# Order of the semaphore waits in the Vector engine's per-tile expert result stage (bias add, gate multiply, hand-over to the scatter-add)

A Trainium2 kernel in raw Bass, reviewed for correctness before it was run.

## The reference

~~~python
import numpy as np
import jax
import jax.numpy as jnp
def _softmax(x, axis=-1):
    return jax.nn.softmax(x, axis=axis)
def _gelu(x):
    return jax.nn.gelu(x, approximate=True)
def _silu(x):
    return jax.nn.silu(x)
def _sigmoid(x):
    return jax.nn.sigmoid(x)
def _layernorm(x, axis=-1, eps=1e-05):
    m = jnp.mean(x, axis=axis, keepdims=True)
    v = jnp.var(x, axis=axis, keepdims=True)
    return (x - m) / jnp.sqrt(v + eps)
def _scatter_add(tgt, idx, src, axis=0):
    return tgt.at[idx].add(src)
def _segment_sum(src, seg, n):
    return jax.ops.segment_sum(src, seg, n)
kernel_name = 'mk_adaln_d1_jaxref_r4_281666'
def setup_inputs(seed: int=0):
    np.random.seed(seed)
    _w = jnp.asarray
    def _L0_attn_setup():
        import jax, jax.numpy as jnp
        import numpy as np
        B, N, C, H, K = (4, 1024, 256, 16, 2)
        D = C // H
        def _kernel(x):
            return jax.nn.silu(x) + 0.5
        key = jax.random.key(seed)
        ks = jax.random.split(key, 8)
        s = 0.02
        x = jax.random.normal(ks[0], (B, N, C), jnp.float32)
        Wq = jax.random.normal(ks[1], (C, C), jnp.float32) * s
        bq = jnp.zeros((C,), jnp.float32)
        Wk = jax.random.normal(ks[2], (K, C, C), jnp.float32) * s
        bk = jnp.zeros((K, C), jnp.float32)
        Wv = jax.random.normal(ks[3], (K, C, C), jnp.float32) * s
        bv = jnp.zeros((K, C), jnp.float32)
        Wo = jax.random.normal(ks[4], (C, C), jnp.float32) * s
        bo = jnp.zeros((C,), jnp.float32)
        ln_g = jnp.ones((C,), jnp.float32)
        ln_b = jnp.zeros((C,), jnp.float32)
        return dict(x=x, Wq=Wq, bq=bq, Wk=Wk, bk=bk, Wv=Wv, bv=bv, Wo=Wo, bo=bo, ln_g=ln_g, ln_b=ln_b)
    _L0_attn_in = _L0_attn_setup()
    def _L0_ffn_setup():
        import jax, jax.numpy as jnp
        import numpy as np
        H = 256
        I = 4 * H
        E = 8
        K = 2
        B, S = (2, 256)
        STD = 0.02 / np.sqrt(H)
        key = jax.random.key(seed)
        ks = jax.random.split(key, 8)
        x = jax.random.normal(ks[0], (B, S, H), dtype=jnp.float32)
        gate_w = jax.random.normal(ks[1], (H, E), dtype=jnp.float32) * STD
        bias = jnp.zeros((E,), dtype=jnp.float32)
        up_w = jax.random.normal(ks[2], (E, H, I), dtype=jnp.float32) * STD
        up_b = jnp.zeros((E, I), dtype=jnp.float32)
        down_w = jax.random.normal(ks[3], (E, I, H), dtype=jnp.float32) * STD
        down_b = jnp.zeros((E, H), dtype=jnp.float32)
        sw_up = jax.random.normal(ks[4], (H, I), dtype=jnp.float32) * STD
        sb_up = jnp.zeros((I,), dtype=jnp.float32)
        sw_down = jax.random.normal(ks[5], (I, H), dtype=jnp.float32) * STD
        sb_down = jnp.zeros((H,), dtype=jnp.float32)
        return {'x': x, 'gate_w': gate_w, 'bias': bias, 'up_w': up_w, 'up_b': up_b, 'down_w': down_w, 'down_b': down_b, 'sw_up': sw_up, 'sb_up': sb_up, 'sw_down': sw_down, 'sb_down': sb_down}
    _L0_ffn_in = _L0_ffn_setup()
    _L0_c = _w((lambda *s: np.random.randn(*s).astype(np.float32) * 0.05)(1, 256))
    _L0_wmod = _w((lambda *s: np.random.randn(*s).astype(np.float32) * 0.05)(256, 6 * 256) * 256 ** (-0.5))
    _d = {'L0_attn_x': _L0_attn_in['x'], 'L0_attn_Wq': _L0_attn_in['Wq'], 'L0_attn_bq': _L0_attn_in['bq'], 'L0_attn_Wk': _L0_attn_in['Wk'], 'L0_attn_bk': _L0_attn_in['bk'], 'L0_attn_Wv': _L0_attn_in['Wv'], 'L0_attn_bv': _L0_attn_in['bv'], 'L0_attn_Wo': _L0_attn_in['Wo'], 'L0_attn_bo': _L0_attn_in['bo'], 'L0_attn_ln_g': _L0_attn_in['ln_g'], 'L0_attn_ln_b': _L0_attn_in['ln_b'], 'L0_ffn_gate_w': _L0_ffn_in['gate_w'], 'L0_ffn_bias': _L0_ffn_in['bias'], 'L0_ffn_up_w': _L0_ffn_in['up_w'], 'L0_ffn_up_b': _L0_ffn_in['up_b'], 'L0_ffn_down_w': _L0_ffn_in['down_w'], 'L0_ffn_down_b': _L0_ffn_in['down_b'], 'L0_ffn_sw_up': _L0_ffn_in['sw_up'], 'L0_ffn_sb_up': _L0_ffn_in['sb_up'], 'L0_ffn_sw_down': _L0_ffn_in['sw_down'], 'L0_ffn_sb_down': _L0_ffn_in['sb_down'], 'L0_c': _L0_c, 'L0_wmod': _L0_wmod}
    _x0 = _d['L0_attn_x']
    _d['L0_attn_x'] = jax.random.normal(jax.random.fold_in(jax.random.key(seed), 1), (1, 4096, 256), dtype=_x0.dtype)
    del _x0
    return _d
def reference(L0_attn_x, L0_attn_Wq, L0_attn_bq, L0_attn_Wk, L0_attn_bk, L0_attn_Wv, L0_attn_bv, L0_attn_Wo, L0_attn_bo, L0_attn_ln_g, L0_attn_ln_b, L0_ffn_gate_w, L0_ffn_bias, L0_ffn_up_w, L0_ffn_up_b, L0_ffn_down_w, L0_ffn_down_b, L0_ffn_sw_up, L0_ffn_sb_up, L0_ffn_sw_down, L0_ffn_sb_down, L0_c, L0_wmod):
    def _L0_attn_ref(x, Wq, bq, Wk, bk, Wv, bv, Wo, bo, ln_g, ln_b):
        import jax, jax.numpy as jnp
        import numpy as np
        B, N, C, H, K = (4, 1024, 256, 16, 2)
        D = C // H
        def _kernel(x):
            return jax.nn.silu(x) + 0.5
        dtype = x.dtype
        Bn, Nn, Cn = x.shape
        q = x + x @ Wq.T + bq
        ks = x[None] + jnp.einsum('bnc,kdc->kbnd', x, Wk) + bk[:, None, None, :]
        vs = x[None] + jnp.einsum('bnc,kdc->kbnd', x, Wv) + bv[:, None, None, :]
        q = q.reshape(Bn, Nn, H, D).transpose(0, 2, 1, 3)
        ks = ks.reshape(K, Bn, Nn, H, D).transpose(0, 1, 3, 2, 4)
        vs = vs.reshape(K, Bn, Nn, H, D).transpose(0, 1, 3, 2, 4)
        q = _kernel(q)
        ks = _kernel(ks)
        q = q / (jnp.linalg.norm(q, axis=-1, keepdims=True) + 1e-06)
        ks = ks / (jnp.linalg.norm(ks, axis=-1, keepdims=True) + 1e-06)
        scale = Nn ** (-0.5)
        ks = ks.astype(jnp.float32) * scale
        vs = vs.astype(jnp.float32) * scale
        states = jnp.einsum('kbhnd,kbhne->kbhde', ks, vs)
        state = jnp.prod(states, axis=0)
        out = jnp.einsum('bhnd,bhde->bhne', q.astype(jnp.float32), state)
        out = out.astype(dtype)
        out = out.transpose(0, 2, 1, 3).reshape(Bn, Nn, Cn)
        mu = out.mean(axis=-1, keepdims=True)
        var = out.var(axis=-1, keepdims=True)
        out = (out - mu) * jax.lax.rsqrt(var + 1e-05) * ln_g + ln_b
        out = out @ Wo.T + bo
        return out
    def _L0_ffn_ref(x, gate_w, bias, up_w, up_b, down_w, down_b, sw_up, sb_up, sw_down, sb_down):
        import jax, jax.numpy as jnp
        import numpy as np
        H = 256
        I = 4 * H
        E = 8
        K = 2
        B, S = (2, 256)
        STD = 0.02 / np.sqrt(H)
        b, s, h = x.shape
        xf = x.reshape(-1, h)
        T = xf.shape[0]
        scores = jax.nn.sigmoid(xf @ gate_w + bias)
        top_scores, top_idx = jax.lax.top_k(scores, K)
        top_scores = top_scores / (jnp.sum(top_scores, axis=-1, keepdims=True) + 1e-06)
        w = jnp.zeros((T, E), dtype=xf.dtype).at[jnp.arange(T)[:, None], top_idx].add(top_scores)
        up = jnp.einsum('th,ehi->tei', xf, up_w) + up_b
        hact = jax.nn.gelu(up, approximate=False)
        eo = jnp.einsum('tei,eih->teh', hact, down_w) + down_b
        combined = jnp.einsum('teh,te->th', eo * 0.1, w)
        shared = (jax.nn.gelu(xf @ sw_up + sb_up, approximate=False) @ sw_down + sb_down) * 0.1
        out = (shared + combined).reshape(b, s, h)
        out = out / (jnp.max(jnp.abs(out), axis=-1, keepdims=True) + 1e-06)
        return out
    x = L0_attn_x
    mod = (_silu(L0_c) @ L0_wmod).reshape(L0_c.shape[0], 6, 1, -1)
    sa, ca, ga, sb, cb, gb = (mod[:, 0], mod[:, 1], mod[:, 2], mod[:, 3], mod[:, 4], mod[:, 5])
    ga = (2 * (ga >= 0) - 1) * jnp.maximum(jnp.abs(ga), 0.25)
    gb = (2 * (gb >= 0) - 1) * jnp.maximum(jnp.abs(gb), 0.25)
    h = _layernorm(x, axis=-1) * (1 + ca) + sa
    x = x + ga * _L0_attn_ref(h, L0_attn_Wq, L0_attn_bq, L0_attn_Wk, L0_attn_bk, L0_attn_Wv, L0_attn_bv, L0_attn_Wo, L0_attn_bo, L0_attn_ln_g, L0_attn_ln_b)
    h = _layernorm(x, axis=-1) * (1 + cb) + sb
    x = x + gb * _L0_ffn_ref(h, L0_ffn_gate_w, L0_ffn_bias, L0_ffn_up_w, L0_ffn_up_b, L0_ffn_down_w, L0_ffn_down_b, L0_ffn_sw_up, L0_ffn_sb_up, L0_ffn_sw_down, L0_ffn_sb_down)
    return x
_drawn_inputs = setup_inputs
def setup_inputs(seed=0):
    import zlib
    import numpy as np
    out = dict(_drawn_inputs(seed))
    spreads = {'L0_attn_bq': (0.0, 2.0),
     'L0_attn_bk': (0.0, 2.0),
     'L0_attn_bv': (0.0, 0.301),
     'L0_attn_bo': (0.0, 0.33),
     'L0_attn_ln_g': (1.0, 0.6),
     'L0_attn_ln_b': (0.0, 0.8),
     'L0_ffn_bias': (0.0, 0.1),
     'L0_ffn_up_b': (0.0, 0.8),
     'L0_ffn_down_b': (0.0, 0.321),
     'L0_ffn_sb_up': (0.0, 0.8),
     'L0_ffn_sb_down': (0.0, 0.1)}
    factors = {'L0_attn_Wq': 9.223,
     'L0_attn_Wk': 8.0,
     'L0_attn_Wv': 8.0,
     'L0_ffn_up_w': 52.034,
     'L0_ffn_down_w': 8.0,
     'L0_ffn_sw_up': 37.449,
     'L0_ffn_sw_down': 8.0}
    for name, (base, spread) in spreads.items():
        noise = np.random.default_rng([zlib.crc32(name.encode()), seed]).standard_normal(out[name].shape)
        drawn = base * np.exp(spread * noise) if base else spread * noise
        out[name] = jnp.asarray(drawn.astype(out[name].dtype))
    for name, factor in factors.items():
        out[name] = (out[name] * factor).astype(out[name].dtype)
    return out
~~~

## The kernel before

This version passed the check below.

Parts that the change does not touch are left out, as marked.

~~~python
from contextlib import ExitStack
import concourse.bass as bass
from concourse import mybir
ALU = mybir.AluOpType
ACT = mybir.ActivationFunctionType
F32 = mybir.dt.float32
F32R = mybir.dt.float32r
BF16 = mybir.dt.bfloat16
U32 = mybir.dt.uint32
I32 = mybir.dt.int32
AX = mybir.AxisListType
P = 128
N, C = 4096, 256
NT = N // P
TG = 4
NG = NT // TG
CK = C // P
HEADS, D = 16, 16
KV = 2
E, TOPK = 8, 2
INNER = 4 * C
MK = INNER // P
TR = 2 * P
REG = N + TR
ET = N * TOPK // TR + E - 1
ETL = ET + 1
META = 16
ROW = C + META
SLOT = 4 * CK * INNER
EPS_LN, EPS = 1e-5, 1e-6
HALF = 512
SRAW = 229312 - 2 * CK * INNER * 4
# ... lines 33 to 43 left out
def adaln_block(nc, x, Wq, bq, Wk, bk, Wv, bv, Wo, bo, ln_g, ln_b, gate_w, gate_b, up_w, up_b,
# ... lines 45 to 47 left out
    sem = lambda name: ctx.enter_context(nc.semaphore(name))
# ... lines 49 to 64 left out
    RSQRT = 11
# ... lines 66 to 68 left out
    X = keep("X", [P, NT, C], F32)
# ... lines 70 to 137 left out
    XD = 4
    x_in = [sem(f"x_in{q}") for q in range(XD)]
    with ExitStack() as mem, nc.Block() as block:
        ps = [mem.enter_context(nc.psum_tensor(f"set_ps{i}", [P, HALF], F32)) for i in range(8)]
        N_W, N_ROW = 6, 11
# ... lines 143 to 338 left out
    with ExitStack() as mem:
        psG = mem.enter_context(nc.psum_tensor("psG", [P, 4, HALF], F32))
        with ExitStack() as mem1, nc.Block() as block:
            psK = mem1.enter_context(nc.psum_tensor("psK", [P, HALF], F32))
            psQ = mem1.enter_context(nc.psum_tensor("psQ", [P, HALF], F32))
            psT = mem1.enter_context(nc.psum_tensor("psT", [P, 2, HALF], F32))
            @block.vector
            def _(dve):
# ... lines 347 to 379 left out
                def body(g, q, more):
# ... lines 381 to 391 left out
                    STEPS = RSQRT + 3
# ... lines 393 to 537 left out
        GT = s1("GT", [P, 4, CK, P], F32)
        sts = s1("sts", [P, 4, P], F32)
        g_cp, g_tp, g_tc, s_mm, s_dve = [sem(n) for n in ("g_cp", "g_tp", "g_tc", "s_mm", "s_dve")]
        with ExitStack() as mem1, nc.Block() as block:
            psA = mem1.enter_context(nc.psum_tensor("psA", [P, 2, HALF], F32))
            psS = mem1.enter_context(nc.psum_tensor("psS", [P, HALF], F32))
# ... lines 544 to 634 left out
    W = CK * INNER
# ... lines 636 to 681 left out
    PASSES = ((0, 0), (0, 1), (1, 0))
    with ExitStack() as mem, nc.Block() as block:
        psU = mem.enter_context(nc.psum_tensor("psU", [P, 2, HALF], F32))
        psY = mem.enter_context(nc.psum_tensor("psY", [P, 2, HALF], F32))
        psZ = mem.enter_context(nc.psum_tensor("psZ", [P, 2, HALF], F32))
        psO = mem.enter_context(nc.psum_tensor("psO", [P, HALF], F32))
        psM = mem.enter_context(nc.psum_tensor("psM", [P, HALF], F32))
        NORM, GATE, RANK, TOTAL = 0, 64, 96, 128
# ... lines 690 to 886 left out
        def _(dve):
            def body(g, q, att_on, ffn_on):
# ... lines 889 to 894 left out
                def norm_inverse():
                    n = [0]
                    STEPS = RSQRT + 3
# ... lines 898 to 963 left out
                ROUTE = 20
# ... lines 965 to 1168 left out
            link(nc.gpsimd.memset(upto[:], 1.0))
            link(nc.gpsimd.affine_select(out=upto[:], in_=upto[:], compare_op=ALU.is_ge, fill=0.0, base=0,
                                         pattern=[[1, E], [-1, E]], channel_multiplier=0))
            link(nc.gpsimd.memset(prow[:], 0.0))
            nc.gpsimd.iota(prow[:, C:C + 1].bitcast(U32), [[0, 1]], base=N, channel_multiplier=1).then_inc(tb_c, 1)
            staggered(pool, body)
        @block.sync
        def _(sp):
            with sp.Fori(0, NG - 1) as f:
                sp.wait_ge(sh_ev, 2 * f + 2)
                sp.dma_start(shd_v[:, bass.ds(TG * f, TG), :], sh[:]).then_inc(sh_st, 16)
            sp.wait_ge(tab_ok, 2)
            weights(sp, entry(sp, etab, 0, E - 1))
            sp.wait_ge(tb_c, 1)
            sp.wait_ge(tab_ok, 1)
            for e in range(E):
                row = entry(sp, padt, e, E * REG - TR)
                sp.dma_start(hs[bass.ds(row, TR), :].rearrange("(h p) c -> p h c", p=P),
                              prow[:].unsqueeze(1).broadcast_to([P, 2, ROW])).then_inc(pad_st, 16)
            sp.dma_start(shd[N:N + P, :], prow[:, 0:C]).then_inc(end_st, 16)
            sp.wait_ge(sh_st, 16 * NG)
    b3 = Map(nc, after_q)
    dbias = b3("dbias", [P, E, C], F32)
    hin = b3("hin", [P, 2, 2, C], F32)
    meta = b3("meta", [P, 2, 2, META], F32)
    eT = b3("eT", [P, 2, 2, CK, TR], F32R)
    gu = b3("gu", [P, 2, 2, TR], F32)
    gTh = b3("gTh", [P, 2, MK, TR], F32R)
    gTl = b3("gTl", [P, 2, MK, TR], F32R)
    yc = b3("yc", [P, 2, C], F32)
    yb = b3("yb", [P, 2, 2, C], F32)
    names = ("ht_mm", "ht_hi", "ht_lo", "eu_mm", "eu_g", "eu_hi", "eu_lo",
             "ey_mm", "ey_ev", "y_ok", "y_st")
    (ht_mm, ht_hi, ht_lo, eu_mm, eu_g, eu_hi, eu_lo, ey_mm, ey_ev, y_ok,
     y_st) = [sem(n) for n in names]
    h_in = [sem(f"h_in{i}") for i in range(2)]
    m_in = [sem(f"m_in{i}") for i in range(2)]
    MC = MK // 2
    def tiles(eng, body):
        body(0, 0, True, 0)
        body(1, 1, True, 0)
        with eng.Fori(1, ET // 2) as i:
            body(2 * i, 0, True, i)
            body(2 * i + 1, 1, True, i)
        body(ET - 1, 0, False, ET // 2)
    def needed(eng, j):
        return eng.If_ne(eng.to_reg(entry(eng, stab, j, 2)), 2)
    assert ET % 2 == 1
    with ExitStack() as mem, nc.Block() as block:
        psU = mem.enter_context(nc.psum_tensor("psUp", [P, MC, HALF], F32))
        psH = mem.enter_context(nc.psum_tensor("psH", [P, HALF], F32))
        psE = mem.enter_context(nc.psum_tensor("psE", [P, 2, HALF], F32))
        @block.sync
        def _(sp):
            def rows(j, u):
                row = entry(sp, rtab, j, E * REG - TR)
                if later(j, 2):
                    wait(sp, ht_mm, j - 1)
                sp.dma_start(hin[:, u], hs[bass.ds(row, TR), 0:C].rearrange("(h p) c -> p h c", p=P)
                             ).then_inc(h_in[u], 16)
            def ahead(j):
                e = entry(sp, ntab, j, E - 1)
                k = entry(sp, ktab, j, E)
                with sp.If_ne(sp.to_reg(e), 0):
                    wait(sp, w_ok, 2 * k + 2)
                    weights(sp, e)
            sp.wait_ge(scat, 16 * TG * TOPK * NG)
            sp.wait_ge(pad_st, 16 * E)
            rows(0, 0)
            rows(1, 1)
            sp.dma_start(dbias[:], down_b.partition_broadcast(P)).then_inc(db_in, 16)
            ahead(0)
            with sp.Fori(1, ETL // 2) as i:
                with needed(sp, 2 * i - 2):
                    rows(2 * i, 0)
                ahead(2 * i - 1)
                with needed(sp, 2 * i - 1):
                    rows(2 * i + 1, 1)
                ahead(2 * i)
        @block.tensor
        def _(pe):
            def turn_h(j, u, i):
                pe.wait_ge(h_in[u], 16 * i + 16)
                if later(j, 1):
                    pe.wait_ge(ht_lo, j)
                for k in range(CK):
                    for h in range(2):
                        mm = nc.tensor.transpose(psH[:, k * TR + h * P:k * TR + (h + 1) * P],
                                                 hin[:, u, h, k * P:(k + 1) * P], ident[:])
                mm.then_inc(ht_mm, 1)
            def up(j, u):
                slot = entry(pe, stab, j, 2)
                k_exp = entry(pe, ktab, j, E)
                def free(m):
                    if later(j, 1):
                        pe.wait_ge(eu_g, MK * j - MK + m + 1)
                for s in range(2):
                    with pe.If_eq(pe.to_reg(slot), s):
                        pe.wait_ge(w_ok, 2 * k_exp + 2)
                        pe.wait_ge(ht_lo, j + 1)
                        for c in range(MC):
                            free(2 * c + 1)
                            for m in (2 * c, 2 * c + 1):
                                n = 0
                                for k in range(CK):
                                    for a, b in PASSES:
                                        mm = nc.tensor.matmul(psU[:, c, (m % 2) * TR:(m % 2 + 1) * TR],
                                                              wup[s][:, a, k, m * P:(m + 1) * P], eT[:, u, b, k],
                                                              start=(n == 0), stop=(n == 5))
                                        n += 1
                            mm.then_inc(eu_mm, 1)
            def down(j, u, more, i):
                slot = entry(pe, stab, j, 2)
                for s in range(2):
                    with pe.If_eq(pe.to_reg(slot), s):
                        if more:
                            turn_h(j + 2, u, i + 1)
                        if later(j, 2):
                            pe.wait_ge(ey_ev, j - 1)
                        pe.wait_ge(eu_lo, MC * j + MC)
                        for h in range(2):
                            n = 0
                            for m in range(MK):
                                for a, b in PASSES:
                                    mm = nc.tensor.matmul(psE[:, u, h * C:(h + 1) * C],
                                                          (gTh, gTl)[a][:, u, m, h * P:(h + 1) * P], wdn[s][:, b, m],
                                                          start=(n == 0), stop=(n == 3 * MK - 1))
                                    n += 1
                        mm.then_inc(ey_mm, 1)
            turn_h(0, 0, 0)
            up(0, 0)
            turn_h(1, 1, 0)
            def body(j, u, more, i):
                if more:
                    up(j + 1, 1 - u)
                down(j, u, more, i)
            tiles(pe, body)
        @block.scalar
        def _(act):
            def ahead(j):
                e = entry(act, ntab, j, E - 1)
                k = entry(act, ktab, j, E)
                with act.If_ne(act.to_reg(e), 0):
                    slot = entry(act, stab, j, 2)
                    if later(j, 1):
                        wait(act, ey_mm, j)
                    for s in range(2):
                        with act.If_eq(act.to_reg(slot), 1 - s):
                            split_hi(act, k + 1, s)
            def high(j, u):
                act.wait_ge(ht_mm, j + 1)
                nc.scalar.copy(eT[:, u, 0].rearrange("p k n -> p (k n)"), psH[:]).then_inc(ht_hi, 1)
            def gelu(j, u):
                e = entry(act, etab, j, E - 1)
                with needed(act, j):
                    chunks(j, u, e)
            def chunks(j, u, e):
                for c in range(MC):
                    wait(act, eu_mm, MC * j + c + 1)
                    if later(j, 1) or c >= 2:
                        wait(act, eu_lo, MC * j + c - 1)
                    for m in range(2):
                        nc.scalar.activation(gu[:, c % 2, m], psU[:, c, m * TR:(m + 1) * TR], ACT.Gelu,
                                             bias=ubias[:, bass.ds(e * MK + 2 * c + m, 1)]).then_inc(eu_g, 1)
                    act.wait_ge(eu_g, MK * j + 2 * c + 2)
                    if later(j, 2):
                        act.wait_ge(ey_mm, j - 1)
                    nc.scalar.copy(gTh[:, u, 2 * c:2 * c + 2], gu[:, c % 2]).then_inc(eu_hi, 1)
            def body(j, u, more, i):
                with needed(act, j):
                    ahead(j)
                    if more:
                        gelu(j + 1, 1 - u)
                        high(j + 2, u)
            high(0, 0)
            gelu(0, 0)
            high(1, 1)
            tiles(act, body)
        @block.vector
        def _(dve):
            def ahead(j):
                e = entry(dve, ntab, j, E - 1)
                k = entry(dve, ktab, j, E)
                with dve.If_ne(dve.to_reg(e), 0):
                    slot = entry(dve, stab, j, 2)
                    for s in range(2):
                        with dve.If_eq(dve.to_reg(slot), 1 - s):
                            split_lo(dve, k + 1, s)
            def low(j, u):
                dve.wait_ge(ht_hi, j + 1)
                nc.vector.tensor_tensor(eT[:, u, 1].rearrange("p k n -> p (k n)"), psH[:],
                                        f32(eT[:, u, 0].rearrange("p k n -> p (k n)")), ALU.subtract).then_inc(ht_lo, 1)
            def low_g(j, u):
                with needed(dve, j):
                    for c in range(MC):
                        dve.wait_ge(eu_hi, MC * j + c + 1)
                        nc.vector.tensor_tensor(gTl[:, u, 2 * c:2 * c + 2], gu[:, c % 2],
                                                f32(gTh[:, u, 2 * c:2 * c + 2]), ALU.subtract).then_inc(eu_lo, 1)
            def result(j, u, i):
                e = entry(dve, etab, j, E - 1)
                wait(dve, ey_mm, j + 1)
                if later(j, 1):
                    wait(dve, y_ok, j)
                nc.vector.tensor_tensor(yc[:], psE[:, u].rearrange("p (h c) -> p h c", c=C),
                                        dbias[:, bass.ds(e, 1), :].broadcast_to([P, 2, C]), ALU.add).then_inc(ey_ev, 1)
                wait(dve, ey_ev, j + 1)
                wait(dve, m_in[u], 16 * i + 16)
                nc.vector.tensor_tensor(yb[:, u], yc[:],
                                        meta[:, u, :, bass.ds(e + 1, 1)].broadcast_to([P, 2, C]), ALU.mult
                                        ).then_inc(y_ok, 1)
            def body(j, u, more, i):
                with needed(dve, j):
                    ahead(j)
                    if more:
                        low_g(j + 1, 1 - u)
                        low(j + 2, u)
                    result(j, u, i)
            low(0, 0)
            low_g(0, 0)
            low(1, 1)
            dve.wait_ge(db_in, 16)
            tiles(dve, body)
        @block.gpsimd
        def _(pool):
            def tails(j, u):
                row = entry(pool, rtab, j, E * REG - TR)
                with needed(pool, j):
                    pool.dma_start(meta[:, u], hs[bass.ds(row, TR), C:ROW].rearrange("(h p) c -> p h c", p=P)
                                   ).then_inc(m_in[u], 16)
            def body(j, u, more, i):
                with needed(pool, j):
                    add(j, u)
                    if more:
                        tails(j + 2, u)
            def add(j, u):
                wait(pool, y_ok, j + 1)
                for h in range(2):
                    nc.gpsimd.indirect_dma_start(
                        out=shd[:, :], out_offset=bass.IndirectOffsetOnAxis(ap=meta[:, u, h, 0:1].bitcast(U32), axis=0),
                        in_=yb[:, u, h], in_offset=None, compute_op=ALU.add).then_inc(y_st, 16)
                    wait(pool, y_st, 16 * (2 * j + h + 1))
            pool.wait_ge(scat, 16 * TG * TOPK * NG)
            pool.wait_ge(pad_st, 16 * E)
            pool.wait_ge(end_st, 16)
            tails(0, 0)
            tails(1, 1)
            tiles(pool, body)
    b4 = Map(nc, phase)
    acc = b4("acc", [P, NT, C], F32)
    top = b4("top", [P, 2, TG], F32)
    QD = 4
    f_s, f_o = [[sem(f"{n}{i}") for i in range(QD)] for n in ("f_s", "f_o")]
    f_c, f_a, f_ok = [sem(n) for n in ("f_c", "f_a", "f_ok")]
    def groups4(eng, body):
        for q in range(QD):
            body(q, q, 0)
        with eng.Fori(1, NG // QD) as i:
            for q in range(QD):
                body(QD * i + q, q, i)
    with nc.Block() as block:
        @block.sync
        def _(sp):
            def body(g, q, i):
                if later(i, 1):
                    sp.wait_ge(f_s[q], 16 * i)
                sp.dma_start(acc[:, bass.ds(TG * g, TG)], shd_v[:, bass.ds(TG * g, TG), :]).then_inc(f_s[q], 16)
            groups4(sp, body)
        @block.gpsimd
        def _(pool):
            def body(g, q, i):
                wait(pool, f_a, TG * g + TG)
                xg = X[:, bass.ds(TG * g, TG), :]
                nc.gpsimd.tensor_tensor(xg, xg, acc[:, bass.ds(TG * g, TG), :], ALU.add).then_inc(f_ok, 1)
            groups4(pool, body)
        @block.scalar
        def _(act):
            def body(g, q, i):
                if later(i, 1):
                    act.wait_ge(f_o[q], 16 * i)
                act.wait_ge(f_ok, g + 1)
                act.dma_start(out_v[:, bass.ds(TG * g, TG), :], X[:, bass.ds(TG * g, TG), :]).then_inc(f_o[q], 16)
            groups4(act, body)
            for q in range(QD):
                act.wait_ge(f_o[q], 16 * (NG // QD))
        @block.vector
        def _(dve):
            def body(g, q, i):
                n = [0]
                STEPS = 3
                def link(ins):
                    n[0] += 1
                    ins.then_inc(f_c, 1)
                    dve.wait_ge(f_c, STEPS * g + n[0])
                dve.wait_ge(f_s[q], 16 * i + 16)
                link(nc.vector.tensor_reduce(top[:, 0], acc[:, bass.ds(TG * g, TG), :], AX.X, ALU.max,
                                             apply_absolute_value=True))
                link(nc.vector.tensor_scalar(top[:, 0], top[:, 0], EPS, None, ALU.add))
                link(nc.vector.reciprocal(top[:, 1], top[:, 0]))
                for t in range(TG):
                    row = acc[:, bass.ds(TG * g + t, 1), :].rearrange("p a c -> p (a c)")
                    nc.vector.scalar_tensor_tensor(row, row, top[:, 1, t:t + 1], gate_fb[:], ALU.mult, ALU.mult
                                                   ).then_inc(f_a, 1)
            groups4(dve, body)
    ctx.close()
_INS = ["L0_attn_x", "L0_attn_Wq", "L0_attn_bq", "L0_attn_Wk", "L0_attn_bk", "L0_attn_Wv", "L0_attn_bv",
        "L0_attn_Wo", "L0_attn_bo", "L0_attn_ln_g", "L0_attn_ln_b", "L0_ffn_gate_w", "L0_ffn_bias",
        "L0_ffn_up_w", "L0_ffn_up_b", "L0_ffn_down_w", "L0_ffn_down_b", "L0_ffn_sw_up", "L0_ffn_sb_up",
        "L0_ffn_sw_down", "L0_ffn_sb_down", "L0_c", "L0_wmod"]
def kernel(**inputs):
    import numpy as _np
    import concourse.bacc as _bacc
    from concourse.bass_utils import run_bass_kernel_spmd as _run
    nc = _bacc.Bacc("TRN2", target_bir_lowering=False, num_devices=1)
    arrays, args = {}, []
    for name in _INS:
        a = _np.ascontiguousarray(inputs[name])
        arrays[f"in_{name}"] = a
        args.append(nc.dram_tensor(f"in_{name}", a.shape, F32, kind="ExternalInput").ap())
    scratch = [nc.dram_tensor("expert_in", (E * REG, ROW), F32, kind="Internal").ap(),
               nc.dram_tensor("ffn_out", (N + P, C), F32, kind="Internal").ap()]
    out = nc.dram_tensor("out", (1, N, C), F32, kind="ExternalOutput").ap()
    adaln_block(nc, *args, *scratch, out)
    r = _run(nc, [arrays], core_ids=[0])
    return r.results[0]["out"]
~~~

## The change

For each expert tile, `result` adds the down-projection bias to the PSUM result in `psE`, multiplies by the per-row gate weight held in `meta`, and hands `yb` to the GpSimd queue for the scatter-add into `shd`. The change gathers the waits that usually resolve early (`y_ok` for the previous tile, `m_in[u]` for the gate rows) ahead of the wait for the matmul. `ey_mm` becomes the last wait before the PSUM read. Only the wait on `ey_ev` is left between the two Vector instructions.

~~~diff
--- before.py
+++ after.py
@@ -1365,15 +1365,15 @@
                         nc.vector.tensor_tensor(gTl[:, u, 2 * c:2 * c + 2], gu[:, c % 2],
                                                 f32(gTh[:, u, 2 * c:2 * c + 2]), ALU.subtract).then_inc(eu_lo, 1)
             def result(j, u, i):
                 e = entry(dve, etab, j, E - 1)
-                wait(dve, ey_mm, j + 1)
                 if later(j, 1):
                     wait(dve, y_ok, j)
+                wait(dve, m_in[u], 16 * i + 16)
+                wait(dve, ey_mm, j + 1)
                 nc.vector.tensor_tensor(yc[:], psE[:, u].rearrange("p (h c) -> p h c", c=C),
                                         dbias[:, bass.ds(e, 1), :].broadcast_to([P, 2, C]), ALU.add).then_inc(ey_ev, 1)
                 wait(dve, ey_ev, j + 1)
-                wait(dve, m_in[u], 16 * i + 16)
                 nc.vector.tensor_tensor(yb[:, u], yc[:],
                                         meta[:, u, :, bass.ds(e + 1, 1)].broadcast_to([P, 2, C]), ALU.mult
                                         ).then_inc(y_ok, 1)
             def body(j, u, more, i):
~~~

## The check

The check is the build for the chip, then a run in the instruction-level simulator with its race detector on. The run must end, and the outputs must be finite and agree with the reference within bounds. The ways it can end:

A. it passes
B. a data race: two accesses to the same memory (SBUF, PSUM or DRAM) that nothing orders, a PSUM bank conflict among them
C. a semaphore race: a wait that different increments can meet, or an increment or clear that is not ordered with a wait and can change what the wait sees
D. deadlock or hang: instructions wait on each other for ever, whether the build finds the cycle, the simulator stops, or the run times out
E. NaN or inf turns up in an output or on the way
F. wrong values: finite, but they differ from the reference by more than the check allows
G. a read of memory that was never written or still holds another tile's data, or an access out of bounds
H. the build refuses the kernel: no space, an operand or instruction that the hardware rules do not allow, or a check of the builder such as low-precision accumulation
I. the chip stops the program with an error

## The review, before the run

**What the edit changes in ordering.** Both versions issue the same two Vector instructions with the same increments. Before, the add ran after `ey_mm >= j+1` and `y_ok >= j`; the multiply also ran after `ey_ev >= j+1` and `m_in[u] >= 16*i+16`. Now the add runs after `y_ok`, `m_in` and `ey_mm`, and the multiply after those three and `ey_ev`. No wait is lost, and the add gains one. A new data race would need a lost edge, so the serious suspicion is a cycle through the new edge from `m_in(j)` to `ey_ev(j)`.

**Deadlock.** `m_in[u]` for tile j comes from `tails(j, u)` on GpSimd.
- Tiles 0 and 1 get theirs from `tails(0, 0)` and `tails(1, 1)` before `tiles(pool, body)`. These wait only on `scat`, `pad_st` and `end_st`, all produced in the earlier block.
- For j >= 2, `tails(j)` follows `add(j-2)`, which waits for `y_ok >= j-1` and its own `y_st`. `y_ok = j-1` is raised by `result(j-2)`, two tiles earlier in the same in-order Vector stream.
- PE needs `ey_ev >= j-1` before `down(j)`, so it needs `result(j-2)`, not `result(j)`. `tails(j)` reads no semaphore from PE, ACT or SP in the current tile.

For j = 2, `result(0)` raises `y_ok` to 1, `add(0)` runs, `tails(2)` raises `m_in[0]` to 32, and `result(2)` with i = 1 waits for 32. Nothing in that chain needs `ey_ev = 3`. There is no cycle.

**Counts.** ET = 8192/256 + 7 = 39. Parity 0 has tiles 0, 2, ..., 38, which is 20 DMAs and 320 increments; the last wait has i = 19 and asks for 320. Parity 1 has 19 tiles; its last wait has i = 18 and asks for 304. When tiles are skipped, `needed(pool, j)` and `needed(dve, j)` test the same `stab` entry. The same `m_in` wait was already reached on the same path before the edit. `ey_ev` and `y_ok` still rise once per needed tile.

**Semaphore race on `m_in[u]`.** The next DMA on that semaphore, `tails(j+2)`, is issued only after `y_ok >= j+1`. That follows the multiply, which follows the wait. Only one DMA per parity is in flight, so partial increments of two transfers cannot mix.

**Buffers.**
- `yc` is single. It is rewritten by the add of tile j after `wait(dve, y_ok, j)`, so the multiply of tile j-1 has finished reading. Safe.
- `yc` write to read on the same engine is still fenced by `wait(dve, ey_ev, j + 1)`. The Trainium skill's VectorE page says the pipeline drain alone does not make such a read safe, so this wait had to stay, and it did.
- `yb[:, u]` is read by the indirect DMAs of `add(j-2)`. Each is waited through `y_st` before `tails(j)` is issued, and `m_in` still precedes the multiply. Safe.
- `meta[:, u]` is read after `m_in` and refilled only after `add(j)` finishes. Safe.
- `psE[:, u]` is read after `ey_mm >= j+1` and overwritten by `down(j+2)` after `ey_ev >= j+1`. Safe. The other parity uses the other bank of `psE`.
- `dbias` is covered by `dve.wait_ge(db_in, 16)` before the loop.

**ACT and PE consumers.** ACT uses `ey_mm`, which PE raises, and `eu_lo`, which DVE raises earlier in the same body through `low_g`. Neither is delayed in a way that feeds back into `m_in`.

**Build and numerics.** All moved waits use the same `wait` helper with the same expressions, inside the same `needed` block. Operands, shapes and dtypes are unchanged, and so is the arithmetic. Register pressure for `16*i+16` shifts by a few instructions at most.

**Least trusted place.** It is the earlier `m_in` wait, because it can now hold back `ey_ev` and hence PE. That costs time only, since the DMA depends on work two tiles older.

Chances: A 95%, B 1%, C 1%, D 2%, E 0%, F 0%, G 0%, H 1%, I 0%.

Forecast: A.

## The result

The version passed the check.

## An earlier try

An earlier version of this change deadlocked:

~~~text
DeadlockException: Deadlock detected!
simulate(): machine quiescent with 39 timeline(s) still parked — deadlock:
  core 0 I-10453: parked on SemWait { wait: SyncWait { sync_type: semaphore, id: 196, ant_name: Some("sh_ev"), wait_mode: sem_ge_reg, wait_value: None, wait_reg: Some("SP_tmp_6190") }, receive_overhead_ns: 0 }
  core 0 I-10702: parked on DeviceAcquire { device: Engine { engine: Activation, component: WAIT_STAGE }, role: OTHER, parts: DeviceParts { mask: 65535, mode: 0 } }
  core 0 I-10703: parked on DeviceAcquire { device: Engine { engine: Activation, component: WAIT_STAGE }, role: OTHER, parts: DeviceParts { mask: 65535, mode: 0 } }
  core 0 I-2218: parked on DeviceAcquire { device: Engine { engine: PE, component: WAIT_STAGE }, role: OTHER, parts: DeviceParts { mask: 65535, mode: 0 } }
  core 0 I-2218: parked on SemWait { wait: SyncWait { sync_type: semaphore, id: 168, ant_name: Some("zo_ok"), wait_mode: sem_ge_imm, wait_value: Some(4), wait_reg: None }, receive_overhead_ns: 29 }
  core 0 I-2219: parked on DeviceAcquire { device: Engine { engine: PE, component: WAIT_STAGE }, role: OTHER, parts: DeviceParts { mask: 65535, mode: 0 } }
[cut]
~~~

From that version to this one:

~~~diff
--- before.py
+++ after.py
@@ -1165,35 +1165,29 @@
             link(nc.gpsimd.iota(io_t[:], [[1, ETL]], base=0, channel_multiplier=0,
                                 allow_small_or_imprecise_dtypes=True))
             link(nc.gpsimd.iota(io_k[:], [[0, E], [TR, NT // 2]], base=0, channel_multiplier=0,
                                 allow_small_or_imprecise_dtypes=True))
             link(nc.gpsimd.memset(upto[:], 1.0))
             link(nc.gpsimd.affine_select(out=upto[:], in_=upto[:], compare_op=ALU.is_ge, fill=0.0, base=0,
                                          pattern=[[1, E], [-1, E]], channel_multiplier=0))
             link(nc.gpsimd.memset(prow[:], 0.0))
             nc.gpsimd.iota(prow[:, C:C + 1].bitcast(U32), [[0, 1]], base=N, channel_multiplier=1).then_inc(tb_c, 1)
-            pool.wait_ge(tb_c, 1)
-            pool.wait_ge(tab_ok, 1)
-            for e in range(E // 2, E):
-                row = entry(pool, padt, e, E * REG - TR)
-                pool.dma_start(hs[bass.ds(row, TR), :].rearrange("(h p) c -> p h c", p=P),
-                              prow[:].unsqueeze(1).broadcast_to([P, 2, ROW])).then_inc(pad_st, 16)
             staggered(pool, body)
         @block.sync
         def _(sp):
             with sp.Fori(0, NG - 1) as f:
                 sp.wait_ge(sh_ev, 2 * f + 2)
                 sp.dma_start(shd_v[:, bass.ds(TG * f, TG), :], sh[:]).then_inc(sh_st, 16)
             sp.wait_ge(tab_ok, 2)
             weights(sp, entry(sp, etab, 0, E - 1))
             sp.wait_ge(tb_c, 1)
             sp.wait_ge(tab_ok, 1)
-            for e in range(E // 2):
+            for e in range(E):
                 row = entry(sp, padt, e, E * REG - TR)
                 sp.dma_start(hs[bass.ds(row, TR), :].rearrange("(h p) c -> p h c", p=P),
                               prow[:].unsqueeze(1).broadcast_to([P, 2, ROW])).then_inc(pad_st, 16)
             sp.dma_start(shd[N:N + P, :], prow[:, 0:C]).then_inc(end_st, 16)
             sp.wait_ge(sh_st, 16 * NG)
     b3 = Map(nc, after_q)
     dbias = b3("dbias", [P, E, C], F32)
     hin = b3("hin", [P, 2, 2, C], F32)
     meta = b3("meta", [P, 2, 2, META], F32)
@@ -1366,25 +1360,25 @@
                                         f32(eT[:, u, 0].rearrange("p k n -> p (k n)")), ALU.subtract).then_inc(ht_lo, 1)
             def low_g(j, u):
                 with needed(dve, j):
                     for c in range(MC):
                         dve.wait_ge(eu_hi, MC * j + c + 1)
                         nc.vector.tensor_tensor(gTl[:, u, 2 * c:2 * c + 2], gu[:, c % 2],
                                                 f32(gTh[:, u, 2 * c:2 * c + 2]), ALU.subtract).then_inc(eu_lo, 1)
             def result(j, u, i):
                 e = entry(dve, etab, j, E - 1)
-                wait(dve, ey_mm, j + 1)
                 if later(j, 1):
                     wait(dve, y_ok, j)
+                wait(dve, m_in[u], 16 * i + 16)
+                wait(dve, ey_mm, j + 1)
                 nc.vector.tensor_tensor(yc[:], psE[:, u].rearrange("p (h c) -> p h c", c=C),
                                         dbias[:, bass.ds(e, 1), :].broadcast_to([P, 2, C]), ALU.add).then_inc(ey_ev, 1)
                 wait(dve, ey_ev, j + 1)
-                wait(dve, m_in[u], 16 * i + 16)
                 nc.vector.tensor_tensor(yb[:, u], yc[:],
                                         meta[:, u, :, bass.ds(e + 1, 1)].broadcast_to([P, 2, C]), ALU.mult
                                         ).then_inc(y_ok, 1)
             def body(j, u, more, i):
                 with needed(dve, j):
                     ahead(j)
                     if more:
                         low_g(j + 1, 1 - u)
                         low(j + 2, u)
~~~

## Which parts matter

Each of these was run through the same check:

- the change without its part at lines 1369 to 1372 (from `wait(dve, ey_mm, j + 1)`) of the kernel before: failed with a data race ("RaceCondition: Single-core race (core 0) / READ(meta_6294) without proper synchronization with prior op WRITE(meta_6294) that updates m_in0 to 16, but this READ only waited on m_in0 >= 0. The prior op is SDMA packets on SWDGE queue 0 (qPoolDynamic) engines 0,1,2,3,4,5,6,7,8,9,10,11,12,13,14,15 (#64 on engine 0). / Prior Instruction I-9804 :  PL DMACopy out=[dt.float32@meta_6294_set:[[64, 128], [16, 2], [1, 16]], R64[Pool_bcreg0_lo:Pool_bcreg0_hi]] in=[dt.float32@expert_in_set:R[Pool_tmp_9802][[272, 128], [34816, 2], [1, 16]], R64[Pool_bcreg0_lo:Pool_bcre")
- the change without its part at lines 1375 to 1375 (from `wait(dve, m_in[u], 16 * i + 16)`) of the kernel before: passed the check

## Why

**What the change is.** Both orders of `result` contain the same waits and the same two Vector instructions. Swapping the `ey_mm` and `y_ok` waits only reorders waits with nothing issued between them. The one real difference is that `wait(dve, m_in[u], 16 * i + 16)` now stands before the add instead of before the multiply. The add and `ey_ev` therefore gain one predecessor, and the multiply loses none.

**The read of `meta`.** The run without the part at lines 1369 to 1372 applies only the removal, so no `m_in` wait is left in `result`. It fails with "READ(meta_6294) without proper synchronization", where the read "only waited on m_in0 >= 0". The write "updates m_in0 to 16", which is the first DMA on `m_in[0]`, `tails(0, 0)`. This wait is thus what orders the reads of `meta` after the load.

There are two readers. The Vector multiply reads the gate columns, and GpSimd's `add` uses `meta[:, u, h, 0:1]` as scatter offsets. `add` has no wait on `m_in`; it waits for `y_ok` before its first scatter, so it inherits the ordering through the Vector engine. The tool text is cut before it names the reader. GpSimd having issued the load does not order the scatter either.

**The removed late wait.** The run without the part at line 1375 keeps both waits and passes, and the change itself passes without the late one. The late one is redundant once the early one stands, which follows from the code: the multiply comes after the early wait in the same queue with the same bound.

**No cycle through the new edge.**
- In GpSimd's code, tile j's load stands after `add(j-2)`, which waits for `y_ok >= j - 1`.
- In the Vector code, `result(j-2)` raises that value and stands two tiles before `result(j)`.
- So `result(j)`, the waiter, depends on an earlier Vector instruction. PE's `down(j)` needs `ey_ev >= j - 1`, which is also `result(j-2)`.
- Tiles 0 and 1 are loaded before `tiles(pool, body)`.

For tile 2, `result(0)` gives `y_ok` 1, `add(0)` finishes, `tails(2, 0)` brings `m_in[0]` to 32, and i = 1 asks for 32. A bound one DMA too high would ask for the load of tile j + 2, which is issued only after the multiply behind this same wait, and would hang (not run).

**No mixing of increments.** `tails(j + 2)` is issued after `add(j)` has seen `y_ok >= j + 1`, hence after tile j's wait. One load per parity is in flight.

**The other buffers.** `yc` is rewritten after `y_ok >= j`, and its read stays behind `wait(dve, ey_ev, j + 1)`. Dropping that wait would expose the same-engine read described on the Trainium skill's "VectorE: DVE Perf Modes" page (not run). `yb[:, u]` is free because `add(j-2)` waits for each `y_st` before tile j's load is issued.

**The earlier try.** It had the old order in `result`, which passes in the kernel before. Its deadlock therefore belongs to the padding DMAs moved to GpSimd. There, `pool.wait_ge(tab_ok, 1)` stood before `staggered(pool, body)`. SP's own `tab_ok` waits stand after its group loop, and SP was parked on `sh_ev`, inside that loop. This fits a `tab_ok` that is raised only after work needing GpSimd's body. The lines that raise `tab_ok` are left out, so that last step is inferred.

**Not settled.** The helpers `wait`, `later` and `entry` and the filling of `stab` are not printed. Whether the change saves time is not shown.

## On a chip

The Trainium skill's "DMA: Bandwidth & Descriptors" page says that only the full increment of 16 means a DMA's data has landed, and the code waits for `16 * i + 16` with one load per parity in flight, so the order should carry over. No run on a chip is shown, and neither is the time the new wait order takes there.

## The review in hindsight

The forecast was right. The step that decided it was the deadlock trace: "`y_ok = j-1` is raised by `result(j-2)`, two tiles earlier in the same in-order Vector stream." That puts the source of `m_in` for tile j before the waiter in code order, so the new edge to `ey_ev` cannot close a cycle.

"No wait is lost, and the add gains one" holds in the code, and the runs agree with it: the change itself, with the early wait alone, passes, the partial run with both waits passes, and neither gives a race on `meta`.

There is one gap. "`meta[:, u]` is read after `m_in`" does not say that GpSimd's `add` reads `meta` for its offsets and gets that order only through the Vector engine's wait and `y_ok`. The move keeps that order, but it should have been stated.

The counts "20 DMAs" and 19 tiles also hold only when all 39 tiles are needed. The later remark on `needed` covers this in part.

## What to carry to other kernels

When a wait is moved earlier in one engine's stream, find the instruction that raises its value and check that nothing it depends on, directly or through other engines, waits for an instruction behind the new position. When the old wait is deleted, check that the new one dominates every access it guarded, including accesses on another engine that are ordered only through a later semaphore; here, deleting it without the replacement gave a data race on `meta`. A wait placed ahead of a whole loop, as in the earlier try, needs the same look at who raises it and when.
